# A change to a kernel

A Trainium2 kernel in raw Bass. Each change is traced through the code before it is run; then its result is given, and at the end why.

## The inputs

From the reference program:

~~~python
kernel_name = 'mk_conv_seq_d2_conv_nhwc512_r2_66afb5'
~~~

The reference program's inputs, by name, type and shape:

~~~text
x: float32 [2, 32, 32, 256]
L0_conv_gamma: float32 [256]
L0_conv_beta: float32 [256]
L0_conv_wq: float32 [256, 256]
L0_conv_bq: float32 [256]
L0_conv_wk: float32 [256, 256]
L0_conv_bk: float32 [256]
L0_conv_wv: float32 [256, 256]
L0_conv_bv: float32 [256]
L0_conv_wp: float32 [256, 256]
L0_conv_bp: float32 [256]
L1_conv_gn_gamma: float32 [256]
L1_conv_gn_beta: float32 [256]
L1_conv_wq: float32 [256, 256]
L1_conv_bq: float32 [256]
L1_conv_wk: float32 [256, 256]
L1_conv_bk: float32 [256]
L1_conv_wv: float32 [256, 256]
L1_conv_bv: float32 [256]
L1_conv_wo: float32 [256, 256]
L1_conv_bo: float32 [256]
~~~

## The kernel

This version passes the check below. Parts that the changes do not touch are left out, as marked.

~~~python
from contextlib import ExitStack
import concourse.bass as bass
from concourse import mybir
F32 = mybir.dt.float32
F32R = mybir.dt.float32r
ALU = mybir.AluOpType
ACT = mybir.ActivationFunctionType
AX_X = mybir.AxisListType.X
P = 128
GROUPS = 32
EPS = (1e-5, 1e-6)
BANK = 512
VECTORS = ("gamma", "beta", "bv", "bq", "bk", "bp")
WIDE = VECTORS[3:]
def two_attention_layers(nc, x, layers, vectors, out):
    IMAGES, N, C = x.shape
    LAYERS = len(layers)
    UNITS = IMAGES * LAYERS
    KC = C // P
    NB = N // P
    HALVES = N // BANK
    CHUNKS = UNITS * HALVES
    QB = BANK // P
    SQ = 32
    BLOCKS = BANK // SQ
    QUARTERS = P // SQ
    BY_PE = 1
    BY_KEYS = 5
    W_COPIES = 2 * QUARTERS
    PER_GROUP = C // GROUPS
    WX = C + 2
    VX = 2 * C + 2
    SCALE = C ** -0.5
    NV = len(VECTORS)
    NR = NB // 2
    TQ = KC * HALVES
    RING = 7
    TILES = 12
    MOVED = 16 * QUARTERS * KC
    P_TILES = 16
    assert C == 256 and N == 1024 and IMAGES == 2 and LAYERS == 2
    x_rows = x.rearrange("b (k p) c -> b p k c", k=NB)
    vectors_of_layer = vectors.rearrange("(a l v) c -> a l v c", a=1, v=NV)
    out_rows = out.rearrange("b (k p) c -> b p k c", k=NB)
    def tile_of(c, kb):
        return (c * NB + kb) % TILES
    def exp_of(c, kb):
        return (c * NB + kb) % P_TILES
# ... lines 49 to 72 left out
    between = nc.dram_tensor("between", [IMAGES, N, C], F32, kind="Internal").ap()
    with ExitStack() as ctx:
        def sb(name, shape, dt=F32, stack=ctx):
            return stack.enter_context(nc.sbuf_tensor(name, shape, dt))
        def ps(name):
            return ctx.enter_context(nc.psum_tensor(name, [P, BANK], F32))
        def sem(name):
            return ctx.enter_context(nc.semaphore(name))
        ident = sb("ident", [P, P])
        group_mean = sb("group_mean", [P, P])
        minus_half = sb("minus_half", [P, KC])
        xnat = sb("xnat", [P, IMAGES, NB, C])
        vec_cols = sb("vec_cols", [P, KC, LAYERS * NV])
        A_hi = sb("A_hi", [P, LAYERS, KC, C], F32R)
        A_lo = sb("A_lo", [P, LAYERS, KC, C], F32R)
        Wx_hi = sb("Wx_hi", [P, LAYERS, KC, WX], F32R)
        Wx_lo = sb("Wx_lo", [P, LAYERS, KC, WX], F32R)
        U0, D0, NATT = 0, KC, KC + 1
        att = sb("att", [P, LAYERS, NATT])
        eps = sb("eps", [P, LAYERS])
        out_bias = sb("out_bias", [P, LAYERS, C])
        moved = sb("moved", [P, KC, NB, QUARTERS, SQ])
        xraw = sb("xraw", [P, KC, N])
        xn_hi = sb("xn_hi", [P, KC, N], F32R)
        xn_lo = sb("xn_lo", [P, KC, N], F32R)
        t_hi = sb("t_hi", [P, KC, N], F32R)
        t_lo = sb("t_lo", [P, KC, N], F32R)
        V = [sb(f"V{i}", [P, NB, VX], F32R) for i in range(2)]
        w_row = sb("w_row", [P, NB])
        R = sb("R", [P, BANK])
        neg_max = sb("neg_max", [P, QB])
        neg_less = sb("neg_less", [P, QB])
        neg_shift = sb("neg_shift", [P, QB])
        folded = sb("folded", [P, 2, BLOCKS])
        w_query = sb("w_query", [2 * SQ, HALVES, BLOCKS])
        spread = sb("spread", [P, BLOCKS])
        S = sb("S", [P, TILES, BANK])
        row_inv = sb("row_inv", [P, 2])
        bn = sb("bn", [P, KC, NR, 6])
        mv = sb("mv", [P, KC, 2])
        gmean = sb("gmean", [P, KC])
# ... lines 114 to 124 left out
        with ExitStack() as early:
# ... lines 126 to 128 left out
            wide = sb("wide", [P, LAYERS, len(WIDE), C], stack=early)
            wqT = sb("wqT", [P, LAYERS, KC, C], stack=early)
            wkT_bk = sb("wkT_bk", [P, LAYERS, KC, C + 1], stack=early)
            wvT = sb("wvT", [P, LAYERS, KC, C], stack=early)
            products = sb("products", [P, LAYERS, NATT, C], stack=early)
        P_hi = sb("P_hi", [P, P_TILES, BANK], F32R)
        P_lo = sb("P_lo", [P, P_TILES, BANK], F32R)
        ring = [ps(f"ring{i}") for i in range(RING)]
        X = ps("X")
        def bank_of(*tile):
            return ring[ring_place[tile] % RING]
        ld_x = [[sem(f"ld_x{b}_{r}") for r in range(NR)] for b in range(IMAGES)]
        ld_w = {(l, k): sem(f"ld_{k}{l}") for l in range(LAYERS) for k in ("wq", "wk", "wv", "wp")}
        st_x = [[sem(f"st_x{b}_{r}") for r in range(NR)] for b in range(IMAGES)]
        mv_x = {(v, r): sem(f"mv_x{v}_{r}") for v in range(1, UNITS) for r in range(NR)}
        ld_vec = sem("ld_vec")
        ld_wide = [sem(f"ld_wide{l}") for l in range(LAYERS)]
        stored = sem("stored")
        po_const = sem("po_const")
        po_bk = sem("po_bk")
        po_resid = sem("po_resid")
        po_r0 = sem("po_r0")
        po_P = sem("po_P")
        po_w = sem("po_w")
        po_xl = sem("po_xl")
        pe_vec = sem("pe_vec")
        pe_wT = sem("pe_wT")
        pe_A = sem("pe_A")
        pe_Wx = sem("pe_Wx")
        pe_ob = sem("pe_ob")
        pe_xT = sem("pe_xT")
        pe_gm = sem("pe_gm")
        pe_gv = sem("pe_gv")
        pe_t = sem("pe_t")
        pe_V = sem("pe_V")
        pe_S = sem("pe_S")
        pe_R = sem("pe_R")
        pe_M = sem("pe_M")
        pe_O = sem("pe_O")
        ac_wT = sem("ac_wT")
        ac_A = sem("ac_A")
        ac_Wx = sem("ac_Wx")
        ac_xT = sem("ac_xT")
        ac_xn = sem("ac_xn")
        ac_xh = sem("ac_xh")
        ac_t = sem("ac_t")
        ac_V = sem("ac_V")
        ac_S = sem("ac_S")
        ac_P = sem("ac_P")
        dv_ones = sem("dv_ones")
        dv_const = sem("dv_const")
        dv_vec = sem("dv_vec")
        dv_A = sem("dv_A")
        dv_Wx = sem("dv_Wx")
        dv_ob = sem("dv_ob")
        dv_att = sem("dv_att")
        dv_turn = sem("dv_turn")
        dv_bn = sem("dv_bn")
        dv_stat = sem("dv_stat")
        dv_xn = sem("dv_xn")
        dv_xl = sem("dv_xl")
        dv_t = sem("dv_t")
        dv_V = sem("dv_V")
        dv_R = sem("dv_R")
        dv_max = sem("dv_max")
        dv_fold = sem("dv_fold")
        dv_X = sem("dv_X")
        dv_shift = sem("dv_shift")
        dv_D = sem("dv_D")
        dv_inv = sem("dv_inv")
        dv_O = sem("dv_O")
        def mean_bank(v):
            return ring[RING - 1][:, C:C + KC] if v == 0 else bank_of("M", v)[:, 0:KC]
        def variance_bank(v):
            return ring[RING - 1][:, C:C + KC] if v == 0 else bank_of("G", v)[:, 0:KC]
        AGGR, DEV, DEV2, VARC, VARE, R0SQ, RERR, RSTD, GAIN, GMUL, SHIFT = range(1, 12)
        STAT = SHIFT
        def count_R(c, kb):
            return c * (NB - 1) + kb
        def wait_for_x_low(engine, v, quarters):
            if v < IMAGES:
                engine.wait_ge(dv_xl, v * TQ + quarters)
            else:
                engine.wait_ge(po_xl, (v - IMAGES) * TQ + quarters)
        block = ctx.enter_context(nc.Block())
        @block.sync
        def _(sp):
            def load_image(b):
                for r in range(NR):
                    sp.dma_start(xnat[:, b, 2 * r:2 * r + 2, :], x_rows[b, :, 2 * r:2 * r + 2, :]
                                 ).then_inc(ld_x[b][r], 16)
            def load_weights(l, names):
                for name in names:
                    sp.dma_start(w_raw[l, name][:], layers[l][name].rearrange("(k p) d -> p k d", p=P)
                                 ).then_inc(ld_w[l, name], 16)
            def load_wide(l):
                at = VECTORS.index(WIDE[0])
                sp.dma_start(wide[:, l], vectors_of_layer[:, l, at:at + len(WIDE), :].to_broadcast([P, len(WIDE), C])
                             ).then_inc(ld_wide[l], 16)
            load_weights(0, ("wq", "wk"))
            load_image(0)
# ... lines 230 to 234 left out
            def load_moved(v, r, n=1):
                source = x[v] if v < IMAGES else between[v - IMAGES]
                pieces = source.rearrange("(t j) (k a c) -> k a j t c", j=SQ, k=KC, c=SQ)
                place = moved[:, :, :, :, :].rearrange("p k i g c -> p k (i g) c")
                tokens = slice(2 * QUARTERS * r, 2 * QUARTERS * (r + n))
                for k in range(KC):
                    for a in range(QUARTERS):
                        sp.dma_start(place[a * SQ:(a + 1) * SQ, k, tokens, :], pieces[k, a, :, tokens, :]
                                     ).then_inc(mv_x[v, r], 16)
            load_moved(1, 0, NR)
            load_image(1)
            for b in range(IMAGES):
                for r, n in ((0, 2), (2, 1), (3, 1)):
                    for i in range(2 * r, 2 * (r + n)):
                        sp.wait_ge(dv_O, b * NB + i + 1)
                        sp.dma_start(between[b, i * P:(i + 1) * P, :], xnat[:, b, i, :]).then_inc(st_x[b][i // 2], 16)
                    sp.wait_ge(dv_turn, b * NR + r + n)
                    for s in range(r, r + n):
                        sp.wait_ge(st_x[b][s], 32)
# ... lines 254 to 260 left out
        def _(pool):
            nc.gpsimd.memset(ident[:], 1.0).then_inc(po_const, 1)
            nc.gpsimd.memset(group_mean[:], 1.0 / PER_GROUP).then_inc(po_const, 1)
            pool.wait_ge(po_const, 2)
# ... lines 265 to 274 left out
            def power(v):
                pool.wait_ge(dv_stat, v * STAT + VARE)
                nc.gpsimd.tensor_tensor(r0[:], var_e[:], minus_half[:], ALU.pow).then_inc(po_r0, 1)
            def residual(u, i):
                if u == 0:
                    pool.wait_ge(pe_xT, i // 2 + 1)
                elif u < IMAGES:
                    pool.wait_ge(ld_x[u][i // 2], 16)
                else:
                    pool.wait_ge(st_x[u - IMAGES][i // 2], 32)
                rows = xnat[:, u % IMAGES, i, :]
                nc.gpsimd.tensor_tensor(rows, rows, out_bias[:, u // IMAGES, :], ALU.add).then_inc(po_resid, 1)
            def p_low(c, kb):
                pool.wait_ge(ac_P, c * NB + kb + 1)
                nc.gpsimd.tensor_tensor(P_lo[:, exp_of(c, kb), :], S[:, tile_of(c, kb), :],
                                        P_hi[:, exp_of(c, kb), :].bitcast(F32), ALU.subtract).then_inc(po_P, 1)
# ... lines 291 to 304 left out
            def x_low(v, q):
                h, k = divmod(q, KC)
                cols = slice(h * BANK, (h + 1) * BANK)
                pool.wait_ge(ac_xh, v * TQ + q + 1)
                nc.gpsimd.tensor_tensor(xn_lo[:, k, cols], xraw[:, k, cols], xn_hi[:, k, cols].bitcast(F32),
                                        ALU.subtract).then_inc(po_xl, 1)
# ... lines 311 to 315 left out
            power(0)
            pool.wait_ge(dv_ob, 1)
            for u in range(UNITS):
                for i in range(NB):
# ... lines 320 to 332 left out
        def _(act):
            act.dma_start(vec_rows[:], vectors).then_inc(ld_vec, 16)
            def raw_rows(r, bank):
                act.wait_ge(pe_xT, r + 1)
                nc.scalar.copy(xraw[:, :, 2 * r * P:2 * (r + 1) * P], bank[:, :].rearrange("p (k n) -> p k n", k=KC)
                               ).then_inc(ac_xT, 1)
            def weight_transposed(l, n):
                bank, dst = ((ring[4], wqT[:, l]), (ring[5], wkT_bk[:, l, :, 0:C]), (X, wvT[:, l]))[n]
                act.wait_ge(pe_wT, 3 * l + n + 1)
                nc.scalar.copy(dst, bank[:, :].rearrange("p (k c) -> p k c", k=KC)).then_inc(ac_wT, 1)
            def A_high(l, k):
                bank = ring[4 * l + k]
                act.wait_ge(pe_A, KC * l + k + 1)
                nc.scalar.activation(A_hi[:, l, k, :], bank[:, 0:C], ACT.Identity, scale=SCALE)
                nc.scalar.activation(Wx_hi[:, l, k, C:C + 1], bank[:, C:C + 1], ACT.Identity, scale=SCALE
                                     ).then_inc(ac_A, 1)
            def Wx_high(l, k):
                bank = ring[2 + k][:, 0:C] if l == 0 else X[:, k * C:(k + 1) * C]
                act.wait_ge(pe_Wx, KC * l + (k + 1 if l == 0 else KC))
                nc.scalar.copy(Wx_hi[:, l, k, 0:C], bank).then_inc(ac_Wx, 1)
            def normalise(v, q):
                h, k = divmod(q, KC)
                act.wait_ge(dv_stat, v * STAT + SHIFT)
                cols = slice(h * BANK, (h + 1) * BANK)
                nc.scalar.activation(xraw[:, k, cols], xraw[:, k, cols], ACT.Identity, bias=shift[:, k:k + 1],
                                     scale=gain[:, k:k + 1]).then_inc(ac_xn, 1)
            def xn_high(v, q):
                h, k = divmod(q, KC)
                if v:
                    act.wait_ge(pe_S, v * 2 * NB)
                if v:
                    act.wait_ge(ac_xn, (v - 1) * TQ + q + 1)
                else:
                    act.wait_ge(dv_xn, q + 1)
                cols = slice(h * BANK, (h + 1) * BANK)
                nc.scalar.copy(xn_hi[:, k, cols], xraw[:, k, cols]).then_inc(ac_xh, 1)
            weight_transposed(0, 0)
            weight_transposed(0, 1)
            for r in range(NR):
                raw_rows(r, ring[2 + r % 2])
                if r == 1:
                    A_high(0, 0)
            A_high(0, 1)
            weight_transposed(0, 2)
            weight_transposed(1, 0)
            Wx_high(0, 0)
            Wx_high(0, 1)
            weight_transposed(1, 1)
            weight_transposed(1, 2)
            xn_high(0, 0)
            xn_high(0, 1)
            for k in range(KC):
                A_high(1, k)
            xn_high(0, 2)
            xn_high(0, 3)
            def t_high(u, h, k):
                act.wait_ge(pe_t, u * TQ + h * KC + k + 1)
                nc.scalar.activation(t_hi[:, k, h * BANK:(h + 1) * BANK], bank_of("t", u, h, k)[:], ACT.Identity,
                                     bias=att[:, u // IMAGES, U0 + k:U0 + k + 1]).then_inc(ac_t, 1)
            def v_high(u, m):
                if u >= 2:
                    act.wait_ge(pe_O, 2 * (u - 1) * QB)
                act.wait_ge(pe_V, u * NB + m + 1)
                nc.scalar.copy(V[u % 2][:, m, 0:C], bank_of("V", u, m)[:, 0:C]).then_inc(ac_V, 1)
            def score_copy(c, kb):
                if c * NB + kb >= TILES:
                    act.wait_ge(po_P, c * NB + kb - TILES + 1)
                act.wait_ge(pe_S, c * NB + kb + 1)
                nc.scalar.copy(S[:, tile_of(c, kb), :], bank_of("S", c, kb)[:]).then_inc(ac_S, 1)
            def exponentials(c, kb):
                if c > 1:
                    act.wait_ge(pe_O, (c - 1) * QB)
                act.wait_ge(dv_D, c * NB + kb + 1)
                tile = tile_of(c, kb)
                nc.scalar.activation(P_hi[:, exp_of(c, kb), :], S[:, tile, :], ACT.Exp)
                nc.scalar.activation(S[:, tile, :], S[:, tile, :], ACT.Exp).then_inc(ac_P, 1)
# ... lines 409 to 467 left out
        def _(dve):
# ... lines 469 to 472 left out
            for l in range(LAYERS):
                nc.vector.memset(eps[:, l:l + 1], EPS[l])
                for wx in (Wx_hi, Wx_lo):
                    last = nc.vector.memset(wx[:, l, :, C + 1:WX].bitcast(F32), 0.0)
            last.then_inc(dv_const, 1)
            dve.wait_ge(dv_const, 1)
            def statistics_of(v, r):
                if v == 0:
                    dve.wait_ge(ac_xT, r + 1)
                else:
                    if v > 1:
                        wait_for_x_low(dve, v - 1, TQ)
                    dve.wait_ge(mv_x[v, 0 if v == 1 or r == 1 else r], MOVED)
                    nc.vector.transpose(xraw[:, :, 2 * r * P:2 * (r + 1) * P],
                                        moved[:, :, 2 * r:2 * r + 2].rearrange("p k i g c -> p k (i g c)")
                                        ).then_inc(dv_turn, 1)
                    dve.wait_ge(dv_turn, (v - 1) * NR + r + 1)
                for k in range(KC):
                    last = nc.vector.bn_stats(bn[:, k, r, :], xraw[:, k, 2 * r * P:2 * (r + 1) * P])
                last.then_inc(dv_bn, 1)
            def A_low(l, k):
                bank = ring[4 * l + k]
                dve.wait_ge(ac_A, KC * l + k + 1)
                nc.vector.scalar_tensor_tensor(A_lo[:, l, k, :], bank[:, 0:C], SCALE,
                                               A_hi[:, l, k, :].bitcast(F32), ALU.mult, ALU.subtract)
                nc.vector.scalar_tensor_tensor(Wx_lo[:, l, k, C:C + 1], bank[:, C:C + 1], SCALE,
                                               Wx_hi[:, l, k, C:C + 1].bitcast(F32), ALU.mult, ALU.subtract
                                               ).then_inc(dv_A, 1)
            def Wx_low(l, k):
                bank = ring[2 + k][:, 0:C] if l == 0 else X[:, k * C:(k + 1) * C]
                dve.wait_ge(ac_Wx, KC * l + (k + 1 if l == 0 else KC))
                nc.vector.tensor_tensor(Wx_lo[:, l, k, 0:C], bank, Wx_hi[:, l, k, 0:C].bitcast(F32), ALU.subtract
                                        ).then_inc(dv_Wx, 1)
            def attention_vector(l, n):
                bq, bk = (wide[:, l, WIDE.index(name), :] for name in ("bq", "bk"))
                dve.wait_ge(ld_wide[l], 16)
                nc.vector.tensor_tensor_reduce(out=products[:, l, n, :], in0=w_raw[l, "wk"][:, n, :] if n < KC else bk,
                                               in1=bq, scale=SCALE, scalar=0.0, op0=ALU.mult, op1=ALU.add,
                                               accum_out=att[:, l, n:n + 1]).then_inc(dv_att, 1)
            def output_bias(l):
                dve.wait_ge(ld_wide[l], 16)
                dve.wait_ge(pe_ob, LAYERS)
                nc.vector.tensor_tensor(out_bias[:, l, :], ring[RING - 1][:, l * C:(l + 1) * C], wide[:, l, WIDE.index("bp"), :],
                                        ALU.add).then_inc(dv_ob, 1)
            def channel_statistics(v):
                dve.wait_ge(dv_bn, v * NR + NR)
                for k in range(KC):
                    last = nc.vector.bn_aggr(mv[:, k, :], bn[:, k, :, :].rearrange("p b s -> p (b s)"))
                last.then_inc(dv_stat, 1)
            def group_deviation(v):
                at = v * STAT
                dve.wait_ge(pe_gm, v + 1)
                nc.vector.tensor_copy(gmean[:], mean_bank(v))
                dve.wait_ge(dv_stat, at + AGGR)
                nc.vector.tensor_tensor(dev[:], mv[:, :, 0], mean_bank(v), ALU.subtract).then_inc(dv_stat, 1)
                dve.wait_ge(dv_stat, at + DEV)
                nc.vector.tensor_tensor(dev2[:], dev[:], dev[:], ALU.mult).then_inc(dv_stat, 1)
                dve.wait_ge(dv_stat, at + DEV2)
                nc.vector.tensor_tensor(var_c[:], dev2[:], mv[:, :, 1], ALU.add).then_inc(dv_stat, 1)
            def variance(v):
                dve.wait_ge(pe_gv, v + 1)
                nc.vector.tensor_scalar(var_e[:], variance_bank(v), eps[:, v // IMAGES:v // IMAGES + 1], None, ALU.add
                                        ).then_inc(dv_stat, 1)
            def affine_map(v):
                at = v * STAT
                gamma, beta = (vec_cols[:, :, (v // IMAGES) * NV + n] for n in range(2))
                dve.wait_ge(po_r0, v + 1)
                nc.vector.tensor_tensor(r0sq[:], r0[:], r0[:], ALU.mult).then_inc(dv_stat, 1)
                dve.wait_ge(dv_stat, at + R0SQ)
                nc.vector.scalar_tensor_tensor(r_err[:], r0sq[:], -0.5, var_e[:], ALU.mult, ALU.mult
                                               ).then_inc(dv_stat, 1)
                dve.wait_ge(dv_stat, at + RERR)
                nc.vector.scalar_tensor_tensor(rstd[:], r_err[:], 1.5, r0[:], ALU.add, ALU.mult).then_inc(dv_stat, 1)
                dve.wait_ge(dv_stat, at + RSTD)
                nc.vector.tensor_tensor(gain[:], rstd[:], gamma, ALU.mult).then_inc(dv_stat, 1)
                dve.wait_ge(dv_stat, at + GAIN)
                nc.vector.tensor_tensor(gain_mean[:], gain[:], gmean[:], ALU.mult).then_inc(dv_stat, 1)
                dve.wait_ge(dv_stat, at + GMUL)
                nc.vector.tensor_tensor(shift[:], beta, gain_mean[:], ALU.subtract).then_inc(dv_stat, 1)
            def normalise(v, quarters=range(TQ)):
                dve.wait_ge(dv_stat, v * STAT + SHIFT)
                for q in quarters:
                    h, k = divmod(q, KC)
                    cols = slice(h * BANK, (h + 1) * BANK)
                    nc.vector.tensor_scalar(xraw[:, k, cols], xraw[:, k, cols], gain[:, k:k + 1], shift[:, k:k + 1],
                                            ALU.mult, ALU.add).then_inc(dv_xn, 1)
            def xn_low(v, q):
                h, k = divmod(q, KC)
                cols = slice(h * BANK, (h + 1) * BANK)
                dve.wait_ge(ac_xh, v * TQ + q + 1)
                nc.vector.tensor_tensor(xn_lo[:, k, cols], xraw[:, k, cols], xn_hi[:, k, cols].bitcast(F32),
                                        ALU.subtract).then_inc(dv_xl, 1)
            dve.wait_ge(pe_vec, 1)
            nc.vector.tensor_copy(vec_cols[:], X[:, 0:KC * LAYERS * NV].rearrange("p (k r) -> p k r", k=KC)
                                  ).then_inc(dv_vec, 1)
            for r in range(NR):
                statistics_of(0, r)
            channel_statistics(0)
            group_deviation(0)
            A_low(0, 0)
            variance(0)
            A_low(0, 1)
            affine_map(0)
            normalise(0, range(0, 2))
            xn_low(0, 0)
            xn_low(0, 1)
            attention_vector(0, 0)
            attention_vector(0, 1)
            normalise(0, range(2, 4))
            for k in range(KC):
                Wx_low(0, k)
            xn_low(0, 2)
            xn_low(0, 3)
            def t_low(u, h, k):
                dve.wait_ge(ac_t, u * TQ + h * KC + k + 1)
                cols = slice(h * BANK, (h + 1) * BANK)
                nc.vector.scalar_tensor_tensor(t_lo[:, k, cols], bank_of("t", u, h, k)[:],
                                               att[:, u // IMAGES, U0 + k:U0 + k + 1],
                                               t_hi[:, k, cols].bitcast(F32), ALU.add, ALU.subtract).then_inc(dv_t, 1)
            def v_low(u, m):
                bank = bank_of("V", u, m)
                dve.wait_ge(ac_V, u * NB + m + 1)
                nc.vector.tensor_tensor(V[u % 2][:, m, C + 2:VX], bank[:, 0:C], V[u % 2][:, m, 0:C].bitcast(F32),
                                        ALU.subtract)
                nc.vector.tensor_scalar(w_row[:, m:m + 1], bank[:, C:C + 1], att[:, u // IMAGES, D0:D0 + 1], None,
                                        ALU.add).then_inc(dv_V, 1)
            def running_max(c, kb):
                dve.wait_ge(ac_S, c * NB + kb + 1)
                if kb > 1:
                    dve.wait_ge(dv_R, count_R(c, kb - 1))
                earlier = R[:] if kb > 1 else S[:, tile_of(c, 0), :]
                nc.vector.tensor_tensor(R[:], bank_of("S", c, kb)[:], earlier, ALU.max).then_inc(dv_R, 1)
            def query_maxima(c):
                dve.wait_ge(pe_R, c + 1)
                nc.vector.tensor_reduce(neg_max[:], X[:, :].rearrange("p (j n) -> p j n", j=QB), AX_X, ALU.max,
                                        negate=True).then_inc(dv_max, 1)
            def query_shift(c):
                dve.wait_ge(dv_V, c // 2 * NB + (c % 2 + 1) * QB)
                w = w_row[:, (c % 2) * QB:(c % 2 + 1) * QB]
                dve.wait_ge(dv_max, c + 1)
                nc.vector.tensor_tensor(neg_less[:], neg_max[:], w, ALU.subtract).then_inc(dv_shift, 1)
                dve.wait_ge(dv_shift, 2 * c + 1)
                nc.vector.tensor_tensor(neg_shift[:], neg_less[:], w, ALU.add).then_inc(dv_shift, 1)
            def maxima_to_all(c, meanwhile=lambda: None):
                half, quarter, n = 2 * SQ, SQ, c - BY_PE
# ... lines 618 to 640 left out
                nc.vector.tensor_tensor(spread[0:half, :], at[3][0:half], w, ALU.add)
                nc.vector.tensor_tensor(spread[half:P, :], at[3][0:half], w, ALU.add).then_inc(dv_X, 1)
                dve.wait_ge(dv_X, 2 * n + 1)
                nc.vector.transpose(X[:], spread[:, :, None].to_broadcast([P, BLOCKS, SQ])).then_inc(dv_X, 1)
            def shifted(c, kb):
                if c < BY_PE:
                    dve.wait_ge(pe_M, c + 1)
                else:
                    dve.wait_ge(dv_X, 2 * (c - BY_PE) + 2)
                tile = S[:, tile_of(c, kb), :]
                nc.vector.tensor_tensor(tile, X[:], tile, ALU.add).then_inc(dv_D, 1)
            def output(c, j):
                n, bank = c * QB + j, bank_of("O", c, j)
                inv = row_inv[:, n % 2:n % 2 + 1]
                dve.wait_ge(pe_O, n + 1)
                nc.vector.reciprocal(inv, bank[:, C:C + 1]).then_inc(dv_inv, 1)
                dve.wait_ge(po_resid, n + 1)
                dve.wait_ge(dv_inv, n + 1)
                rows = xnat[:, (c // 2) % IMAGES, (c % 2) * QB + j, :]
                nc.vector.scalar_tensor_tensor(rows, bank[:, 0:C], inv, rows, ALU.mult, ALU.add).then_inc(dv_O, 1)
            for k in range(KC):
                t_low(0, 0, k)
            for k in range(KC):
                A_low(1, k)
            attention_vector(0, 2)
            for k in range(KC):
                t_low(0, 1, k)
            for l in range(LAYERS):
                output_bias(l)
            for k in range(KC):
                Wx_low(1, k)
            statistics_of(1, 0)
            for kb in range(1, NB):
                running_max(0, kb)
                if kb >= NR:
                    if kb > NR:
                        attention_vector(1, kb - NR - 1)
                else:
                    statistics_of(1, kb)
                if kb == NR:
                    channel_statistics(1)
            group_deviation(1)
            for m in range(QB):
                v_low(0, m)
# ... lines 685 to 736 left out
                def statistics_again():
                    if more:
                        variance(u + 1)
                        affine_map(u + 1)
# ... lines 741 to 778 left out
        def _(pe):
            def transpose_weight(l, n):
                name, bank = (("wq", ring[4]), ("wk", ring[5]), ("wv", X))[n]
                pe.wait_ge(ld_w[l, name], 16)
                if l:
                    pe.wait_ge(ac_wT, n + 1)
                elif name == "wv":
                    pe.wait_ge(dv_vec, 1)
                for kd in range(KC):
                    for kc in range(KC):
                        last = nc.tensor.transpose(bank[:, kd * C + kc * P:kd * C + (kc + 1) * P],
                                                   w_raw[l, name][:, kc, kd * P:(kd + 1) * P], ident[:])
                last.then_inc(pe_wT, 1)
            def A_product(l, mc):
                bank = ring[4 * l + mc]
                pe.wait_ge(ac_wT, 3 * l + 2)
                pe.wait_ge(po_bk, l + 1)
                for kd in range(KC):
                    last = nc.tensor.matmul(bank[:, 0:C + 1], wqT[:, l, kd, mc * P:(mc + 1) * P],
                                            wkT_bk[:, l, kd, :], start=(kd == 0), stop=(kd == KC - 1))
                last.then_inc(pe_A, 1)
            def Wx_product(l, mc):
                pe.wait_ge(ac_wT, 3 * l + 3)
                pe.wait_ge(ld_w[l, "wp"], 16)
                bank = ring[2 + mc][:, 0:C] if l == 0 else X[:, mc * C:(mc + 1) * C]
                for kd in range(KC):
                    last = nc.tensor.matmul(bank, wvT[:, l, kd, mc * P:(mc + 1) * P],
                                            w_raw[l, "wp"][:, kd, :], start=(kd == 0), stop=(kd == KC - 1))
                last.then_inc(pe_Wx, 1)
            def output_bias(l):
                pe.wait_ge(ld_w[l, "wp"], 16)
                r = l * NV + VECTORS.index("bv")
                for kd in range(KC):
                    last = nc.tensor.matmul(ring[RING - 1][:, l * C:(l + 1) * C], vec_cols[:, kd, r:r + 1].to_broadcast([P, P]),
                                            w_raw[l, "wp"][:, kd, :], start=(kd == 0), stop=(kd == KC - 1))
                last.then_inc(pe_ob, 1)
            def transpose_rows(bank, r):
                for k in range(KC):
                    for i in range(2):
                        last = nc.tensor.transpose(bank[:, (2 * k + i) * P:(2 * k + i + 1) * P],
                                                   xnat[:, 0, 2 * r + i, k * P:(k + 1) * P], ident[:])
                last.then_inc(pe_xT, 1)
            def wait_for_bank(*tile):
                n = ring_place[tile] - RING
                if n < 0:
                    if tile[0] == "S":
                        pe.wait_ge(dv_A, LAYERS * KC)
                    if ring_place[tile] == RING - 1:
                        pe.wait_ge(dv_ob, LAYERS)
                    return
                kind, *at = ring_order[n]
                if kind == "t":
                    pe.wait_ge(dv_t, at[0] * TQ + at[1] * KC + at[2] + 1)
                elif kind == "M":
                    pe.wait_ge(dv_stat, at[0] * STAT + DEV)
                elif kind == "G":
                    pe.wait_ge(dv_stat, at[0] * STAT + VARE)
                elif kind == "V":
                    pe.wait_ge(dv_V, at[0] * NB + at[1] + 1)
                elif kind == "O":
                    pe.wait_ge(dv_O, at[0] * QB + at[1] + 1)
                elif at[1] == 0:
                    pe.wait_ge(ac_S, at[0] * NB + 1)
                else:
                    pe.wait_ge(dv_R, count_R(*at))
            def mean_of_groups(v):
                if v == 0:
                    pe.wait_ge(ac_xT, NR)
                else:
                    wait_for_bank("M", v)
                pe.wait_ge(dv_stat, v * STAT + AGGR)
                nc.tensor.matmul(mean_bank(v), group_mean[:], mv[:, :, 0], start=True, stop=True).then_inc(pe_gm, 1)
            def variance_of_groups(v):
                if v:
                    wait_for_bank("G", v)
                pe.wait_ge(dv_stat, v * STAT + VARC)
                nc.tensor.matmul(variance_bank(v), group_mean[:], var_c[:], start=True, stop=True).then_inc(pe_gv, 1)
            def keep_running(n):
                for _ in range(n):
                    nc.tensor.matmul(ring[RING - 1][:, 0:P], R[:, 0:P], R[:, 0:P], start=True, stop=True)
            pe.wait_ge(dv_ones, 1)
            keep_running(6)
            pe.wait_ge(po_const, 5)
            transpose_weight(0, 0)
            pe.wait_ge(ld_vec, 16)
            for k in range(KC):
                last = nc.tensor.transpose(X[:, k * LAYERS * NV:(k + 1) * LAYERS * NV],
                                           vec_rows[:, k * P:(k + 1) * P], ident[0:LAYERS * NV, 0:LAYERS * NV])
            last.then_inc(pe_vec, 1)
            transpose_weight(0, 1)
            for r in range(NR):
                pe.wait_ge(ld_x[0][r], 16)
                if r >= 2:
                    pe.wait_ge(ac_xT, r - 1)
                transpose_rows(ring[2 + r % 2], r)
                if r < KC:
                    A_product(0, r)
            transpose_weight(0, 2)
            output_bias(0)
            transpose_weight(1, 0)
            mean_of_groups(0)
            Wx_product(0, 0)
            variance_of_groups(0)
            Wx_product(0, 1)
            transpose_weight(1, 1)
            transpose_weight(1, 2)
            pe.wait_ge(dv_stat, VARE)
            output_bias(1)
            for mc in range(KC):
                A_product(1, mc)
            Wx_product(1, 0)
            def t_product(u, h, k):
                l = u // IMAGES
                if k == 0:
                    wait_for_x_low(pe, u, (h + 1) * KC)
                if u == 0:
                    if h == 0:
                        pe.wait_ge(dv_A, KC)
                    else:
                        pe.wait_ge(dv_Wx, KC)
                wait_for_bank("t", u, h, k)
                bank = bank_of("t", u, h, k)
                cols = slice(h * BANK, (h + 1) * BANK)
                mine = slice(k * P, (k + 1) * P)
                for kc in range(KC):
                    nc.tensor.matmul(bank[:], A_lo[:, l, kc, mine], xn_hi[:, kc, cols], start=(kc == 0), stop=False)
                    nc.tensor.matmul(bank[:], A_hi[:, l, kc, mine], xn_lo[:, kc, cols], start=False, stop=False)
                    last = nc.tensor.matmul(bank[:], A_hi[:, l, kc, mine], xn_hi[:, kc, cols],
                                            start=False, stop=(kc == KC - 1))
                last.then_inc(pe_t, 1)
            def values(u, m):
                l = u // IMAGES
                wait_for_bank("V", u, m)
                wait_for_x_low(pe, u, (m // QB + 1) * KC)
                bank = bank_of("V", u, m)[:, 0:WX]
                rows = slice(m * P, (m + 1) * P)
                for kc in range(KC):
                    nc.tensor.matmul(bank, xn_lo[:, kc, rows], Wx_hi[:, l, kc, :], start=(kc == 0), stop=False)
                    nc.tensor.matmul(bank, xn_hi[:, kc, rows], Wx_lo[:, l, kc, :], start=False, stop=False)
                    last = nc.tensor.matmul(bank, xn_hi[:, kc, rows], Wx_hi[:, l, kc, :],
                                            start=False, stop=(kc == KC - 1))
                last.then_inc(pe_V, 1)
            def scores(c, kb):
                u, h = divmod(c, 2)
                pe.wait_ge(dv_t, u * TQ + (h + 1) * KC)
                wait_for_bank("S", c, kb)
                bank = bank_of("S", c, kb)
                keys = slice(kb * P, (kb + 1) * P)
                cols = slice(h * BANK, (h + 1) * BANK)
                for kc in range(KC):
                    nc.tensor.matmul(bank[:], xn_lo[:, kc, keys], t_hi[:, kc, cols], start=(kc == 0), stop=False)
                    nc.tensor.matmul(bank[:], xn_hi[:, kc, keys], t_lo[:, kc, cols], start=False, stop=False)
                    last = nc.tensor.matmul(bank[:], xn_hi[:, kc, keys], t_hi[:, kc, cols],
                                            start=False, stop=(kc == KC - 1))
                last.then_inc(pe_S, 1)
            def maxima_by_query(c):
                pe.wait_ge(dv_R, count_R(c, NB - 1))
                if c:
                    pe.wait_ge(dv_D, c * NB)
                else:
                    pe.wait_ge(dv_Wx, LAYERS * KC)
                for j in range(QB):
                    last = nc.tensor.transpose(X[:, j * P:(j + 1) * P], R[:, j * P:(j + 1) * P], ident[:])
                last.then_inc(pe_R, 1)
            def shift_to_all(c):
                pe.wait_ge(dv_shift, 2 * c + 2)
                for j in range(QB):
                    last = nc.tensor.transpose(X[:, j * P:(j + 1) * P], neg_shift[:, j:j + 1].to_broadcast([P, P]),
                                               ident[:])
                last.then_inc(pe_M, 1)
            def attend(c, j, kb):
                v, tile, mine = V[(c // 2) % 2], exp_of(c, kb), slice(j * P, (j + 1) * P)
                bank = bank_of("O", c, j)
                nc.tensor.matmul(bank[:, 0:C + 2], P_hi[:, tile, mine], v[:, kb, 0:C + 2], start=(kb == 0), stop=False)
                nc.tensor.matmul(bank[:, 0:C], P_hi[:, tile, mine], v[:, kb, C + 2:VX], start=False, stop=False)
                last = nc.tensor.matmul(bank[:, 0:C + 2], P_lo[:, tile, mine], v[:, kb, 0:C + 2],
                                        start=False, stop=(kb == NB - 1))
                if kb == NB - 1:
                    last.then_inc(pe_O, 1)
            def attention(c, behind, statistics=False):
                pe.wait_ge(po_P, (c + 1) * NB)
                for j in range(QB):
                    wait_for_bank("O", c, j)
                    for kb in range(NB):
                        attend(c, j, kb)
                        if statistics and (j, kb) == (0, 6):
                            mean_of_groups(c // 2 + 1)
                        if statistics and (j, kb) == (1, 2):
                            variance_of_groups(c // 2 + 1)
                    if j in behind:
                        behind[j]()
            def attention_by_keys(c, kb):
                pe.wait_ge(po_P, c * NB + kb + 1)
                for j in range(QB):
                    if kb == 0:
                        wait_for_bank("O", c, j)
                    attend(c, j, kb)
            for h in range(HALVES):
                for k in range(KC):
                    t_product(0, h, k)
            Wx_product(1, 1)
            for kb in range(NB):
                scores(0, kb)
            for m in range(NB):
                values(0, m)
                if m == 0:
                    mean_of_groups(1)
                if m == 2:
                    maxima_by_query(0)
                if m == 3:
                    variance_of_groups(1)
                if m == 5:
                    shift_to_all(0)
            for kb in range(NB):
                scores(1, kb)
            for kb in range(NB):
                attention_by_keys(0, kb)
            for k in range(KC):
                t_product(1, 0, k)
            for u in range(1, UNITS):
                before, first, second = 2 * u - 1, 2 * u, 2 * u + 1
                more = u < UNITS - 1
                def second_half():
                    for k in range(KC):
                        t_product(u, 1, k)
                def next_first_half():
                    if more:
                        for k in range(KC):
                            t_product(u + 1, 0, k)
# ... lines 1008 to 1026 left out
def kernel(**inputs):
# ... lines 1028 to 1033 left out
    def dram(name, a):
        a = _np.ascontiguousarray(a)
        arrays[f"in_{name}"] = a
        return nc.dram_tensor(f"in_{name}", a.shape, _mybir.dt.from_np(a.dtype), kind="ExternalInput").ap()
# ... lines 1038 to 1040 left out
    out = nc.dram_tensor("out_0", inputs["x"].shape, _mybir.dt.float32, kind="ExternalOutput").ap()
# ... lines 1042 to 1046 left out
~~~

## The check

Each version is built for the chip and then run in the instruction-level simulator with its race detector on. The run must end, and the outputs must be finite and agree with the reference within bounds. A version can fail by a data race, a semaphore race, a deadlock, NaN or inf, wrong values, a read of memory that it has not written, or a refusal by the build. The simulator fills memory that was never written with NaN and refuses most reads of bytes that still belong to an earlier tile. The race detector takes semaphore waits and drains, with what follows from them, as order. Queue order serves between TensorE's matmuls and transposes, except in the row-tile case below; on another engine it does not order a compute instruction's write after an earlier compute instruction's read, whatever the distance. It also counts as data races, when nothing orders them, two engines on one PSUM bank and 32-partition quadrant, reads included; two matmuls from different row tiles of one tiling mode into one bank and quadrant; and two Pool instructions in which different Q7 cores both read or both write the same 16 partitions, the cores being counted from each operand's start partition. A wait on an engine's compute instruction covers its earlier compute instructions. Most reads of SBUF or PSUM bytes last written under another tensor's name are refused, padding included.

## Change 1, to the kernel above

~~~diff
--- before.py
+++ after.py
@@ -11,7 +11,7 @@
 EPS = (1e-5, 1e-6)
 BANK = 512
 VECTORS = ("gamma", "beta", "bv", "bq", "bk", "bp")
-WIDE = VECTORS[3:]
+WIDE = VECTORS[3:5]
 def two_attention_layers(nc, x, layers, vectors, out):
     IMAGES, N, C = x.shape
     LAYERS = len(layers)
@@ -90,6 +90,7 @@
         U0, D0, NATT = 0, KC, KC + 1
         att = sb("att", [P, LAYERS, NATT])
         eps = sb("eps", [P, LAYERS])
+        bias_col = sb("bias_col", [P, LAYERS, KC])
         out_bias = sb("out_bias", [P, LAYERS, C])
         moved = sb("moved", [P, KC, NB, QUARTERS, SQ])
         xraw = sb("xraw", [P, KC, N])
@@ -156,6 +157,7 @@
         pe_A = sem("pe_A")
         pe_Wx = sem("pe_Wx")
         pe_ob = sem("pe_ob")
+        pe_oa = sem("pe_oa")
         pe_xT = sem("pe_xT")
         pe_gm = sem("pe_gm")
         pe_gv = sem("pe_gv")
@@ -180,6 +182,7 @@
         dv_vec = sem("dv_vec")
         dv_A = sem("dv_A")
         dv_Wx = sem("dv_Wx")
+        dv_oc = sem("dv_oc")
         dv_ob = sem("dv_ob")
         dv_att = sem("dv_att")
         dv_turn = sem("dv_turn")
@@ -197,6 +200,8 @@
         dv_D = sem("dv_D")
         dv_inv = sem("dv_inv")
         dv_O = sem("dv_O")
+        def bias_bank(l):
+            return ring[3][:, C + l * KC:C + (l + 1) * KC]
         def mean_bank(v):
             return ring[RING - 1][:, C:C + KC] if v == 0 else bank_of("M", v)[:, 0:KC]
         def variance_bank(v):
@@ -370,14 +375,14 @@
             weight_transposed(0, 1)
             for r in range(NR):
                 raw_rows(r, ring[2 + r % 2])
-                if r == 1:
+                if r == 2:
                     A_high(0, 0)
             A_high(0, 1)
             weight_transposed(0, 2)
             weight_transposed(1, 0)
+            weight_transposed(1, 1)
             Wx_high(0, 0)
             Wx_high(0, 1)
-            weight_transposed(1, 1)
             weight_transposed(1, 2)
             xn_high(0, 0)
             xn_high(0, 1)
@@ -509,11 +514,15 @@
                 nc.vector.tensor_tensor_reduce(out=products[:, l, n, :], in0=w_raw[l, "wk"][:, n, :] if n < KC else bk,
                                                in1=bq, scale=SCALE, scalar=0.0, op0=ALU.mult, op1=ALU.add,
                                                accum_out=att[:, l, n:n + 1]).then_inc(dv_att, 1)
-            def output_bias(l):
-                dve.wait_ge(ld_wide[l], 16)
+            def bias_columns():
                 dve.wait_ge(pe_ob, LAYERS)
-                nc.vector.tensor_tensor(out_bias[:, l, :], ring[RING - 1][:, l * C:(l + 1) * C], wide[:, l, WIDE.index("bp"), :],
-                                        ALU.add).then_inc(dv_ob, 1)
+                for l in range(LAYERS):
+                    nc.vector.tensor_tensor(bias_col[:, l, :], bias_bank(l), vec_cols[:, :, l * NV + VECTORS.index("bp")],
+                                            ALU.add).then_inc(dv_oc, 1)
+            def output_biases():
+                dve.wait_ge(pe_oa, 1)
+                nc.vector.tensor_copy(out_bias[:, :, :], ring[RING - 1][:, :].rearrange("p (l c) -> p l c", l=LAYERS)
+                                      ).then_inc(dv_ob, 1)
             def channel_statistics(v):
                 dve.wait_ge(dv_bn, v * NR + NR)
                 for k in range(KC):
@@ -574,13 +583,14 @@
             A_low(0, 1)
             affine_map(0)
             normalise(0, range(0, 2))
+            Wx_low(0, 0)
             xn_low(0, 0)
             xn_low(0, 1)
             attention_vector(0, 0)
             attention_vector(0, 1)
             normalise(0, range(2, 4))
-            for k in range(KC):
-                Wx_low(0, k)
+            bias_columns()
+            Wx_low(0, 1)
             xn_low(0, 2)
             xn_low(0, 3)
             def t_low(u, h, k):
@@ -665,8 +675,7 @@
             attention_vector(0, 2)
             for k in range(KC):
                 t_low(0, 1, k)
-            for l in range(LAYERS):
-                output_bias(l)
+            output_biases()
             for k in range(KC):
                 Wx_low(1, k)
             statistics_of(1, 0)
@@ -807,11 +816,21 @@
                 last.then_inc(pe_Wx, 1)
             def output_bias(l):
                 pe.wait_ge(ld_w[l, "wp"], 16)
+                pe.wait_ge(ac_xT, NR)
                 r = l * NV + VECTORS.index("bv")
-                for kd in range(KC):
-                    last = nc.tensor.matmul(ring[RING - 1][:, l * C:(l + 1) * C], vec_cols[:, kd, r:r + 1].to_broadcast([P, P]),
-                                            w_raw[l, "wp"][:, kd, :], start=(kd == 0), stop=(kd == KC - 1))
+                for k in range(KC):
+                    for kd in range(KC):
+                        last = nc.tensor.matmul(bias_bank(l)[:, k:k + 1], w_raw[l, "wp"][:, kd, k * P:(k + 1) * P],
+                                                vec_cols[:, kd, r:r + 1], start=(kd == 0), stop=(kd == KC - 1))
                 last.then_inc(pe_ob, 1)
+            def output_biases_to_all():
+                pe.wait_ge(dv_oc, LAYERS)
+                pe.wait_ge(dv_stat, VARE)
+                for l in range(LAYERS):
+                    for k in range(KC):
+                        last = nc.tensor.transpose(ring[RING - 1][:, l * C + k * P:l * C + (k + 1) * P],
+                                                   bias_col[:, l, k:k + 1].to_broadcast([P, P]), ident[:])
+                last.then_inc(pe_oa, 1)
             def transpose_rows(bank, r):
                 for k in range(KC):
                     for i in range(2):
@@ -824,7 +843,7 @@
                     if tile[0] == "S":
                         pe.wait_ge(dv_A, LAYERS * KC)
                     if ring_place[tile] == RING - 1:
-                        pe.wait_ge(dv_ob, LAYERS)
+                        pe.wait_ge(dv_ob, 1)
                     return
                 kind, *at = ring_order[n]
                 if kind == "t":
@@ -871,36 +890,37 @@
                 if r >= 2:
                     pe.wait_ge(ac_xT, r - 1)
                 transpose_rows(ring[2 + r % 2], r)
-                if r < KC:
-                    A_product(0, r)
+                if r == 0:
+                    A_product(0, 0)
+            A_product(0, 1)
             transpose_weight(0, 2)
             output_bias(0)
+            mean_of_groups(0)
             transpose_weight(1, 0)
-            mean_of_groups(0)
-            Wx_product(0, 0)
+            transpose_weight(1, 1)
             variance_of_groups(0)
-            Wx_product(0, 1)
-            transpose_weight(1, 1)
+            for mc in range(KC):
+                Wx_product(0, mc)
             transpose_weight(1, 2)
-            pe.wait_ge(dv_stat, VARE)
             output_bias(1)
             for mc in range(KC):
                 A_product(1, mc)
             Wx_product(1, 0)
             def t_product(u, h, k):
                 l = u // IMAGES
-                if k == 0:
-                    wait_for_x_low(pe, u, (h + 1) * KC)
                 if u == 0:
                     if h == 0:
                         pe.wait_ge(dv_A, KC)
                     else:
                         pe.wait_ge(dv_Wx, KC)
+                        pe.wait_ge(dv_oc, LAYERS)
                 wait_for_bank("t", u, h, k)
                 bank = bank_of("t", u, h, k)
                 cols = slice(h * BANK, (h + 1) * BANK)
                 mine = slice(k * P, (k + 1) * P)
                 for kc in range(KC):
+                    if k == 0:
+                        wait_for_x_low(pe, u, h * KC + kc + 1)
                     nc.tensor.matmul(bank[:], A_lo[:, l, kc, mine], xn_hi[:, kc, cols], start=(kc == 0), stop=False)
                     nc.tensor.matmul(bank[:], A_hi[:, l, kc, mine], xn_lo[:, kc, cols], start=False, stop=False)
                     last = nc.tensor.matmul(bank[:], A_hi[:, l, kc, mine], xn_hi[:, kc, cols],
@@ -973,10 +993,12 @@
                     if kb == 0:
                         wait_for_bank("O", c, j)
                     attend(c, j, kb)
-            for h in range(HALVES):
-                for k in range(KC):
-                    t_product(0, h, k)
+            for k in range(KC):
+                t_product(0, 0, k)
             Wx_product(1, 1)
+            for k in range(KC):
+                t_product(0, 1, k)
+            output_biases_to_all()
             for kb in range(NB):
                 scores(0, kb)
             for m in range(NB):
~~~

### Trace

1. Hunks in diff order.
- `WIDE = VECTORS[3:5]`: "bq" and "bk" only; `wide` shrinks.
- New SBUF `bias_col` [P, 2, 2]; new semaphores `pe_oa`, `dv_oc`.
- `bias_bank(l)`: `ring[3]`, columns 256:258 for l=0 and 258:260 for l=1.
- ACT order: `A_high(0, 0)` after r=2; `weight_transposed(1, 1)` before both `Wx_high(0, k)`.
- DVE: `output_bias` becomes `bias_columns` (reads `ring[3]`, increments `dv_oc` twice) and `output_biases` (reads `ring[6]`, increments `dv_ob` once). `Wx_low(0, 0)` moves before `xn_low(0, 0)`; `Wx_low(0, 1)` follows `bias_columns()`.
- PE: `output_bias(l)` writes `ring[3]`; `output_biases_to_all` transposes into `ring[6]`; the `dv_ob` wait becomes 1.
- PE order: `A_product(0, 1)` after the row loop; `mean_of_groups(0)`, `transpose_weight(1, 0)`, `transpose_weight(1, 1)`, `variance_of_groups(0)`, both Wx products, `transpose_weight(1, 2)`, `output_bias(1)`. The `dv_stat, VARE` wait leaves that place.
- `t_product` waits per kc and on `dv_oc`; `Wx_product(1, 1)` goes between the two halves of t.

2. Is narrowing `WIDE` safe? `load_wide` takes vectors 3 and 4, and `attention_vector` indexes "bq" and "bk" only. The new sum takes "bp" from `vec_cols[:, :, l * NV + 5]`, rows 5 and 11 of the 12. `vec_cols` is written whole by DVE with `dv_vec`. DVE's later waits on `dv_stat`, raised by later DVE instructions, cover that write before `bias_columns`. Closed.

3. Are the new operands legal and right? In `output_bias`, lhsT is `w_raw[l, "wp"][:, kd, k*P:(k+1)*P]`, fp32 [128,128]; the moving operand is one fp32 column; the output is [128,1] in PSUM. Output partition m of column k is the sum over input channels of wp[., k*128+m]*bv, the transposed form of the old row result. Then `transpose` of `bias_col[:, l, k:k+1].to_broadcast([P, P])` gives out[i, j] = bias_col[j] in every row i, placed at l*256 + k*128 + j. The copy rearranges 512 columns as (l c), matching `out_bias`. PE's read of `vec_cols` is covered by the `dv_vec` wait in `transpose_weight(0, 2)`. Values agree.

4. Do `start` flags in `ring[3]` damage sums? The four bias groups each run kd=0,1 to the end before the next start. `Wx_product(0, 1)` starts between the two layers' groups, at columns 0:256. The Trainium skill (PSUM) states that the first matmul of a group clears written bits over the bank, not the data. No group is open when another starts, so columns 256:258 keep their values.

5. Does `output_bias(0)` meet the raw-row copies? PE transposes r=1 and r=3 into `ring[3]`, all 512 columns; ACT reads them in `raw_rows` and raises `ac_xT`. The new `pe.wait_ge(ac_xT, NR)` needs 4, which is after the r=3 copy. That also clears `ring[2]` for `Wx_product(0, 0)`. Closed.

6. Can the early chain deadlock? PE r=2 needs `ac_xT` 1 and r=3 needs 2. ACT copies 0, 1, 2, then `A_high(0, 0)` needs `pe_A` 1, given after r=0. ACT r=3 needs `pe_xT` 4, which needs nothing further from ACT. `A_high(0, 1)` needs `pe_A` 2, `weight_transposed(0, 2)` needs `pe_wT` 3, then 4 and 5 for layer 1; PE gives 5 after `transpose_weight(1, 1)`, which waits `ac_wT` 2. `mean_of_groups(0)` needs `dv_stat` 1, and DVE reaches it after four copies. `variance_of_groups(0)` needs VARC, and DVE's `A_low(0, 0)` comes after VARC. `Wx_product(0, k)` needs `ac_wT` 3, already on ACT's path. No cycle.

7. What about the DVE side? `Wx_low(0, 0)` needs `ac_Wx` 1, and `bias_columns` needs `pe_ob` 2. PE reaches `output_bias(1)` after `transpose_weight(1, 2)`, which needs only `ac_wT` 3. No PE wait before it rests on `dv_xl` or `dv_oc`. No cycle.

8. Who touches `ring[3]` after `Wx_product(0, 1)`? That product writes columns 0:256 and raises `pe_Wx` to 2. ACT's `Wx_high(0, 1)` waits `pe_Wx` >= 2 and reads `ring[3][:, 0:C]`. DVE reads the bank in `bias_columns` and `Wx_low(0, 1)`. PE writes columns 258:260 in `output_bias(1)`. Is each pair ordered?

9. ACT read against the DVE read in `bias_columns`: before it, DVE runs `xn_low(0, 0)`, which waits `ac_xh` >= 1. `xn_high(0, 0)` is issued on ACT after `Wx_high(0, 1)`, and a wait on an engine's compute instruction covers its earlier compute instructions. Ordered. `Wx_low(0, 1)` also waits `ac_Wx` 2 and follows `pe_ob` 2. Ordered.

10. ACT read against the PE write in `output_bias(1)`: after `Wx_product(0, 1)`, PE executes `transpose_weight(1, 2)` with `pe.wait_ge(ld_w[1, "wv"], 16)` and `pe.wait_ge(ac_wT, 3)`. The third `ac_wT` increment is `weight_transposed(0, 2)`, four ACT calls before `Wx_high(0, 1)`. Then `output_bias(1)` waits `ld_w[1, "wp"]` 16 and `ac_xT` 4, the latter also earlier on ACT. `ac_Wx` is not waited on by PE here. In the other direction, `Wx_high(0, 1)` waits `pe_Wx` 2, raised before `output_bias(1)`, so it does not order that write either. The weight load is issued by SP; lines 230-234 are left out, but the printed weight DMA itself carries no wait on ACT.

11. Could an older wait cover it? Before the change, `output_bias` wrote `ring[6]`, and `pe.wait_ge(dv_stat, VARE)` guarded it against DVE's variance read of that bank. The move to `ring[3]` makes ACT the reader to guard against. Even if the VARE wait remained, DVE reaches VARE with `ac_A` 1 only, so it would not cover `Wx_high(0, 1)`.

12. Do disjoint columns help? The PE write is at 258:260 and the ACT read at 0:256, in the same 2 KiB bank, across all four quadrants. The Trainium skill (PSUM) says accesses by two engines to one bank and quadrant collide whatever the columns, and asks for a guard by bank and quadrant. The check counts this as a data race. The pair is unordered: ACT's copy of 256 columns can start when `pe_Wx` reaches 2, while PE goes on to four transposes and then the bias matmuls.

13. Remaining places. `t_product(0, 1, k)` waits `dv_Wx` 2 and `dv_oc` 2, so bank reuse is guarded. `output_biases_to_all` waits `dv_oc` 2 and VARE before `ring[6]`; the first ring tile there waits `dv_ob` 1, raised by the copy. With k=0 visiting kc=0,1, `t_product` waits `dv_xl` (`po_xl` for u of 2 and 3) for both quarters before k=1. Pool's printed `dv_ob` wait of 1 is now met by the copy for both layers. Pool lines 320-332 are left out, so no claim is made on further waits there.

14. Weighing: values, operands and the traced early semaphore chain hold. The one fault met is PE's `output_bias(1)` write to `ring[3]`, with no order against ACT's `Wx_high(0, 1)` read of the same bank. No wait on any schedule orders them, and it lies in the preamble, before any output. The forecast is a data race in the form of a PSUM bank conflict.

Verdict before the run: it fails with a data race (chance of passing: 6 in 100).

### Result

The version failed with a data race.

~~~text
PsumBankConflict: PSUM bank conflict (core 0): Activation READ(ring3) and the earlier PE WRITE(ring3) both use PSUM bank 3, partitions 0-31, and nothing orders them: the earlier instruction is PE instruction #66 and engine Activation is only synchronized with PE instructions through #58.
Prior Instruction I-2238 :  PE Matmult out=[dt.float32@ring3_set+259:[[512, 128], [1, 1]]] in=[dt.float32@vec_cols_set+20:[[24, 128], [1, 1]], dt.float32@w_wp1_set+384:[[512, 128], [1, 128]]] start_tensor_calc=False stop_tensor_calc=True tile_size=(128, 128) tile_position=(0, 0)  update:S[pe_ob]++1
Current Instruction I-540 : ACT TensorCopy wait:S[pe_Wx]>=2 out=[dt.float32r@Wx_hi_set+258:[[1032, 128], [1, 256]]] in=[dt.float32@ring3_set:[[512, 128], [1, 256]]]  update:S[ac_Wx]++1
~~~

## Trying a fix

Step 10 of the trace found this. The message's PE instruction #66, raising `pe_ob`, is the last matmul of `output_bias(1)` (column 259 of ring3); I-540 is `Wx_high(0, 1)`, reading 256 columns. PE must wait for `ac_Wx` at 2 before that call.

~~~diff
--- before.py
+++ after.py
@@ -903,4 +903,5 @@
                 Wx_product(0, mc)
             transpose_weight(1, 2)
+            pe.wait_ge(ac_Wx, KC)
             output_bias(1)
             for mc in range(KC):
~~~

`ac_Wx` reaches 2 when `Wx_high(0, 1)` ends, so its ring3 read precedes all PE writes of `output_bias(1)`. It needs only `pe_Wx` 2 and `pe_wT` 5, both raised earlier on PE, so no cycle forms. Later `ac_Wx` increments need `pe_Wx` 4, after the wait. DVE reads ring3 only after `pe_ob` 2. The remaining risk is a second fault in the new bias path or in left-out lines, which looks small. Chance of passing: 90 in 100.

The patched version passed the check.

The run confirms that the wait removes the conflict and that the chain ends with agreeing values; the patched version was not run on a chip. It cures the fault and gives up the overlap of `Wx_high(0, 1)` with `output_bias(1)`. "PE must wait" is too strong, since a bank that ACT does not read would also serve. "It needs only `pe_Wx` 2 and `pe_wT` 5" omits `pe_xT` 4 and `pe_A` 2, also raised earlier.

## Why change 1 failed

The deciding rule is that two engines on one bank and quadrant need an order even at disjoint columns; it comes from the check and from the Trainium skill's PSUM page. Before the change `output_bias` wrote `ring[6]`, which ACT does not read in this phase, and VARE guarded the layer-1 call against DVE.

By the PSUM page a real overlap raises an error and can corrupt the read, so a chip is exposed; whether these timings overlap is not run.

The trace in hindsight. The forecast was right, by the right cause: step 10 decided it, and step 12 applied the bank rule.

Step 7 is false in "which needs only `ac_wT` 3": `transpose_weight(1, 2)` also waits `ld_w[1, "wv"]` at 16, as step 10 itself says. The printed DMA of that load carries no wait on ACT; its call is in left-out lines, but the message confirms that the order is missing, so the finding stands.

Step 13 calls "bank reuse" guarded for `t_product(0, 1, k)`, which rests on the left-out `ring_place`. The trace named no second fault, and the run of the patched version showed none. That run settles that the early chain ends with the added `ac_Wx` wait, and that the transposed bias computation agrees with the reference.

To carry over. When small PSUM results move into a spare column range of another bank, list every access by another engine, read or write, to any column of that bank in the quadrants that the results occupy. For each, find waits, direct or through other engines, that order it before or after the new matmul.
